# A change to a kernel

A Trainium2 kernel in raw Bass for eight cores. Each change is traced through the code before it is run; then its result is given, and at the end why.

## The inputs

From the reference program:

~~~python
kernel_name = 'mk_seq_postln_d1_jaxref_2048_e5bb43'
def setup_inputs(seed: int = 0):
    np.random.seed(seed)
    _w = jnp.asarray
    def _L0_attn_setup():
        import jax, jax.numpy as jnp
        import numpy as np
        H, KVH, DH = (16, 4, 128)
        EPS = 1e-08
        def _rmsnorm(t, gamma):
            ms = jnp.mean(t * t, axis=-1, keepdims=True)
            return t * jax.lax.rsqrt(ms + EPS) * gamma
        key = jax.random.key(seed)
        ks = jax.random.split(key, 5)
        d = H * DH
        kv_d = KVH * DH
        x = jax.random.normal(ks[0], (2, 2048, d), dtype=jnp.float32)
        Wq = jax.random.normal(ks[1], (d, d), dtype=jnp.float32) * d ** (-0.5)
        Wk = jax.random.normal(ks[2], (d, kv_d), dtype=jnp.float32) * d ** (-0.5)
        Wv = jax.random.normal(ks[3], (d, kv_d), dtype=jnp.float32) * d ** (-0.5)
        Wo = jax.random.normal(ks[4], (d, d), dtype=jnp.float32) * d ** (-0.5)
        q_gamma = jnp.ones((DH,), dtype=jnp.float32)
        k_gamma = jnp.ones((DH,), dtype=jnp.float32)
        return {'x': x, 'Wq': Wq, 'Wk': Wk, 'Wv': Wv, 'Wo': Wo, 'q_gamma': q_gamma, 'k_gamma': k_gamma}
    _L0_attn_in = _L0_attn_setup()
    def _L0_ffn_setup():
        import jax, jax.numpy as jnp
        import numpy as np
        DIM_IN = 2048
        DIM_HIDDEN = 8192
        key = jax.random.key(seed)
        k_x, k_g, k_u, k_d = jax.random.split(key, 4)
        s_in = 1.0 / np.sqrt(DIM_IN)
        s_hid = 1.0 / np.sqrt(DIM_HIDDEN)
        x = jax.random.normal(k_x, (4, 2048, DIM_IN), dtype=jnp.float32)
        w_gate = jax.random.uniform(k_g, (DIM_HIDDEN, DIM_IN), jnp.float32, -s_in, s_in)
        w_up = jax.random.uniform(k_u, (DIM_HIDDEN, DIM_IN), jnp.float32, -s_in, s_in)
        w_down = jax.random.uniform(k_d, (DIM_IN, DIM_HIDDEN), jnp.float32, -s_hid, s_hid)
        return {'x': x, 'w_gate': w_gate, 'w_up': w_up, 'w_down': w_down}
    _L0_ffn_in = _L0_ffn_setup()
    _d = {
        "L0_attn_x": _L0_attn_in["x"],
        "L0_attn_Wq": _L0_attn_in["Wq"],
        "L0_attn_Wk": _L0_attn_in["Wk"],
        "L0_attn_Wv": _L0_attn_in["Wv"],
        "L0_attn_Wo": _L0_attn_in["Wo"],
        "L0_attn_q_gamma": _L0_attn_in["q_gamma"],
        "L0_attn_k_gamma": _L0_attn_in["k_gamma"],
        "L0_ffn_w_gate": _L0_ffn_in["w_gate"],
        "L0_ffn_w_up": _L0_ffn_in["w_up"],
        "L0_ffn_w_down": _L0_ffn_in["w_down"],
    }
    _x0 = _d["L0_attn_x"]
    _d["L0_attn_x"] = jax.random.normal(jax.random.fold_in(jax.random.key(seed), 1), (2, 4096, 2048), dtype=_x0.dtype)
    del _x0
    return _d
~~~

## The kernel

This version passes the check below.

~~~python
import numpy as np
from contextlib import ExitStack
import concourse.bass as bass
import concourse.mybir as mybir
from concourse.bass_utils import run_bass_kernel_spmd
F32 = mybir.dt.float32
F16 = mybir.dt.float16
BF16 = mybir.dt.bfloat16
AX = mybir.AxisListType.X
OP = mybir.AluOpType
ACT = mybir.ActivationFunctionType
B, S, D = 2, 4096, 2048
H, KVH, DH = 16, 4, 128
HID = 8192
NT = 8
NKT = S // 128
NH = NT * H
EPS_RMS = 1e-8
EPS_LN = 1e-5
BIG = 3.0e38
PRING = 12288
TRING = 16384
def item(i):
    hg, s = i // 32, i // 4 % 8
    return hg, s, 7 - s, 4 * hg + i % 4
CH = []
NCH = []
for _i in range(NH):
    _nb = item(_i)[2] + 1
    _kb, _c = 0, 0
    while _kb < _nb:
        _w = 1 if (_nb - _kb) % 2 else 2
        CH.append((_i, _c, _kb, _w))
        _kb += _w
        _c += 1
    NCH.append(_c)
NC = len(CH)
LASTC = [max(n for n in range(NC) if CH[n][0] == i) for i in range(NH)]
MORE = [sum(NCH[j] > 2 for j in range(i + 1)) for i in range(NH)]
PTC = [sum(NCH[j] for j in range(i % 4, i + 1, 4)) for i in range(NH)]
MANY = [sum(NCH[j] > 1 for j in range(i + 1)) for i in range(NH)]
QN = 384
QD = []
_blk = 0
for _n in range(NC):
    _blk += CH[_n][3]
    _prev = QD[-1] if QD else 0
    QD.append(min(QN, int(QN * _blk / (576 * 0.96)), _prev // 16 * 16 + 16))
TM = []
for _n in range(NC):
    _q = QD[_n] - (QD[_n - 1] if _n else 0)
    _w = CH[_n][3]
    TM.append((TM[-1] if TM else 0.0) + (_w * 0.432 + 0.884 * _q if QD[_n] < QN else _w * 0.9))
def upto(times):
    return [sum(t <= TM[n] for t in times) for n in range(NC)]
def span(table, n):
    return range(table[n - 1] if n else 0, table[n])
def when_q(m):
    return TM[min(n for n in range(NC) if QD[n] >= m)]
TEND = [TM[LASTC[i]] for i in range(NH)]
NORM = upto([t + 4.0 for t in TEND])
PV0 = [0]
PVT = []
for _p in range(NH // 2):
    _k = 4 * (item(2 * _p)[2] + 1)
    _len = TEND[2 * _p + 1] - (TEND[2 * _p - 1] if _p else 0.0)
    for _j in range(_k):
        _t = TEND[2 * _p + 1] + (18.0 if _p < 52 else 13.0) + 0.6 * _len * _j / _k
        PVT.append(max(_t, PVT[-1] + (1.5 if _j == 0 else 0.0) if PVT else 0.0))
    PV0.append(PV0[-1] + _k)
VD = upto(PVT)
ZEV = [sum(PV0[p + 1] <= v for p in range(NH // 2)) for v in VD]
QEV = upto([when_q(16 * (u + 1)) for u in range(24)])
XLD = upto([when_q(16 * (u + 1)) + 0.3 for u in range(24)])
_qn = []
for _u in range(24):
    for _j in range(6):
        _qn.append(max(when_q(16 * (_u + 1)) + 5.0 + 1.2 * _j, _qn[-1] if _qn else 0.0))
QNORM = upto(_qn)
QSQ = upto([when_q(16 * (u + 1)) + 2.5 for u in range(24)])
QTR = upto([_qn[6 * u + 5] + 1.0 for u in range(24)])
WPLACE = [0, 1, 2, 3, 4, 0, 1, 2, 3, 5, 6, 4, 0, 1, 2, 3]
WNTH = [WPLACE[:k + 1].count(WPLACE[k]) for k in range(16)]
WFREE = {11: 29, 12: 30, 13: 31, 14: 32, 15: 61}
WQL = upto([60.0, TEND[31] + 20.0, TEND[31] + 50.0, when_q(4 * WFREE[11]) + 0.3,
            TEND[63] + 20.0, TEND[63] + 45.0, TEND[63] + 70.0, when_q(4 * WFREE[15]) + 0.3])
_t3 = TEND[95]
WOL = upto([_t3 + 16.0 + 12.0 * k for k in range(8)])
WOC = upto([_t3 + 16.0 + 12.0 * (k // 4) + 9.0 + 0.8 * (k % 4) for k in range(32)])
FLD = upto([when_q(QN) + 0.3 + 8.0 * k for k in range(5)])
def ring(sizes, cap):
    offs, olds, cur = [], [], 0
    for k, w in enumerate(sizes):
        if cur + w > cap:
            cur = 0
        old = [j for j in range(max(0, k - 40), k)
               if offs[j] < cur + w and cur < offs[j] + sizes[j]]
        live = []
        for j in old:
            if not any(offs[m] < offs[j] + sizes[j] and offs[j] < offs[m] + sizes[m]
                       and offs[m] <= max(offs[j], cur) and
                       offs[m] + sizes[m] >= min(offs[j] + sizes[j], cur + w)
                       for m in range(j + 1, k)):
                live.append(j)
        offs.append(cur)
        olds.append(live)
        cur += w
    return offs, olds
POFF, POLD = ring([512 * (item(i)[2] + 1) for i in range(NH)], PRING)
TOFF, TOLD = ring([1024 * (item(2 * p)[2] + 1) for p in range(NH // 2)], TRING)
def build_program():
    nc = bass.Bass("TRN2", target_bir_lowering=False,
                   dynamic_dma_scratch_size=2048)
    def inp(name, shape):
        return nc.dram_tensor(name, shape, F32, kind="ExternalInput").ap()
    xkv_d = inp("xkv", [8, 4, 128, 4, 512])
    xa_d = inp("xa", [8, 128, 2, 1024])
    xt_d = inp("xt", [NT, 128, 16, 128])
    xq_d = inp("xq", [NT, 128, D])
    wq_d = inp("wq", [16, 128, 4, 512])
    wkv_d = inp("wkv", [8, 128, 2, 1024])
    wo_d = inp("wo", [2, 8, 128, 2, 1024])
    wg_d = inp("wg", [64, 128, 16, 128])
    wu_d = inp("wu", [64, 128, 16, 128])
    wd_d = inp("wd", [64, 128, 4, 512])
    gq_d = inp("gq", [128, DH])
    gk_d = inp("gk", [128, DH])
    mask_d = inp("mask", [128, 512])
    eye_d = nc.inline_tensor(np.eye(128, dtype=np.float32), "eye").ap()
    out_d = nc.dram_tensor("out", [NT * 128, D], F32, kind="ExternalOutput").ap()
    TE, VE, SE, SY, GP = nc.tensor, nc.vector, nc.scalar, nc.sync, nc.gpsimd
    AT_C = 2176
    AT_QZ = AT_C + 3072
    AT_KV = AT_QZ + 32768
    AT_WQ = AT_KV + 65536
    AT_P = AT_WQ + 40960
    AT_XT = AT_P + 24576
    AT_PT = AT_XT + 16384
    AT_EX = AT_PT + 32768
    def at(name, shape, dtype, offset):
        return nc.alloc_sbuf_tensor_at(name, shape, dtype, offset=offset)
    gq = at("gq_s", [128, DH], F32, AT_C)
    gk = at("gk_s", [128, DH], F32, AT_C + 512)
    half = at("half", [128, 4], F32, AT_C + 1024)
    one = at("one", [128, 4], F32, AT_C + 1056)
    mx = at("mx", [128, 8, 4], F32, AT_C + 1088)
    el = at("el", [128, 8, 4], F32, AT_C + 1216)
    ww = at("ww", [128, 8, 4], F32, AT_C + 1344)
    jw = at("jw", [128, 8, 4], F32, AT_C + 1472)
    mm = at("mm", [128, 8], F32, AT_C + 1600)
    ll = at("ll", [128, 8], F32, AT_C + 1632)
    rl = at("rl", [128, 8], F32, AT_C + 1664)
    qs = at("qs", [128, 2, 4], F32, AT_C + 1696)
    qe = at("qe", [128, 2, 4], F32, AT_C + 1728)
    qr = at("qr", [128, 2, 4], F32, AT_C + 1760)
    ks = at("ks", [128, 2, 4], F32, AT_C + 2304)
    ke = at("ke", [128, 2, 4], F32, AT_C + 2336)
    kr = at("kr", [128, 2, 4], F32, AT_C + 2368)
    sa = at("sa", [128, 8, 2], F32, AT_C + 2400)
    sm = at("sm", [128, 8], F32, AT_C + 2464)
    nm = at("nm", [128, 8], F32, AT_C + 2496)
    sv = at("sv", [128, 8], F32, AT_C + 2528)
    se = at("se", [128, 8], F32, AT_C + 2560)
    rs = at("rs", [128, 8], F32, AT_C + 2592)
    sb = at("sb", [128, 8, 4], F32, AT_C + 2624)
    sc = at("sc", [128, 8, 2], F32, AT_C + 2752)
    qz = at("qz", [128, H, 1024], F16, AT_QZ)
    kv = at("kv", [128, KVH, 8192], F16, AT_KV)
    wqr = [at(f"wqr{i}", [128, 4, 512], F32, AT_WQ + 8192 * i if i < 5 else
              AT_KV + 8192 * (i - 5)) for i in range(7)]
    mask32 = at("mask32", [128, 512], F32, AT_EX)
    mask = at("mask_s", [128, 512], BF16, AT_EX + 2048)
    idm32 = at("idm32", [128, 128], F32, AT_EX + 3072)
    idm = at("idm", [128, 128], BF16, AT_EX + 3584)
    q16 = [at(f"q16_{i}", [128, 512], F16, AT_EX + 8192 + 1024 * i) for i in range(2)]
    def sem(name):
        return nc.alloc_semaphore(name)
    d_gam = sem("d_gam")
    d_mask = sem("d_mask")
    s_mask = sem("s_mask")
    s_one = sem("s_one")
    s_half = sem("s_half")
    s_gneg = sem("s_gneg")
    d_wq = [sem(f"d_wq{i}") for i in range(7)]
    d_qt = [sem(f"d_qt{i}") for i in range(2)]
    d_kt = [sem(f"d_kt{i}") for i in range(2)]
    d_xt = [sem(f"d_xt{i}") for i in range(2)]
    s_vev = sem("s_vev")
    s_qn = sem("s_qn")
    s_qsq = sem("s_qsq")
    s_qeps = sem("s_qeps")
    s_qr = sem("s_qr")
    s_qsc = sem("s_qsc")
    def square_q(u, src):
        p = u % 2
        if u >= 2:
            SE.wait_ge(d_qt[p], 16 * (u // 2))
            SE.wait_ge(s_qeps, u - 1)
        for j in range(4):
            sq = SE.activation(q16[p][:, 128 * j:128 * (j + 1)],
                               src[:, 128 * j:128 * (j + 1)], ACT.Square,
                               accum_out=qs[:, p, j:j + 1])
        sq.then_inc(s_qsq, 1)
    def normalise_q(j, u, src):
        p = u % 2
        if j == 0:
            GP.wait_ge(s_qsq, u + 1)
            GP.tensor_scalar(qe[:, p, :], qs[:, p, :], 1.0, DH * EPS_RMS,
                             OP.mult, OP.add).then_inc(s_qeps, 1)
            GP.wait_ge(s_qeps, u + 1)
            GP.tensor_tensor(qr[:, p, :], qe[:, p, :], half[:], op=OP.pow).then_inc(s_qr, 1)
        elif j < 5:
            if j == 1:
                GP.wait_ge(s_qr, u + 1)
            h = j - 1
            GP.tensor_scalar(src[:, 128 * h:128 * (h + 1)], src[:, 128 * h:128 * (h + 1)],
                             qr[:, p, h:h + 1], None, OP.mult).then_inc(s_qsc, 1)
        else:
            GP.wait_ge(s_qsc, 4 * u + 4)
            GP.tensor_tensor(q16[p][:].rearrange("p (a b) -> p a b", a=4),
                             src[:].rearrange("p (a b) -> p a b", a=4),
                             gq[:].unsqueeze(1).broadcast_to([128, 4, DH]),
                             op=OP.mult).then_inc(s_qn, 1)
    def transpose_q(u, hg, s):
        SY.wait_ge(s_qn, u + 1)
        SY.dma_start_transpose(qz[:, 4 * hg:4 * hg + 4, 128 * s:128 * (s + 1)],
                               q16[u % 2][:]).then_inc(d_qt[u % 2], 16)
    xs = [at(f"xs{i}", [128, 2, 1024], F32, (AT_XT if i < 2 else AT_P) + 8192 * (i % 2))
          for i in range(4)]
    x16 = [at(f"x16_{i}", [128, 16, 512], F16, AT_XT if i == 0 else AT_P) for i in range(2)]
    wkv = at("wkv_s", [128, 16, 1024], F16, AT_PT)
    stg = [at(f"stg{i}", [128, 2048], F32, AT_QZ + 8192 + 8192 * i) for i in range(3)]
    q32a = [at(f"q32a{i}", [128, 512], F32,
               (AT_WQ + 3 * 8192 if i < 4 else AT_P + 16384) + 2048 * (i % 4)) for i in range(8)]
    sqk = at("sqk", [128, 512], F32, AT_EX + 4096)
    k16 = [at(f"k16_{i}", [128, 512], F16, AT_EX + 6144 + 1024 * i) for i in range(2)]
    psa = nc.psum_tensor("psa", [128, 8, 512], F32)
    pa = psa.__enter__()
    d_a0 = [sem(f"d_a0_{i}") for i in range(2)]
    d_xa = [sem(f"d_xa{i}") for i in range(4)]
    d_stg = [sem(f"d_stg{i}") for i in range(3)]
    s_wkvc = sem("s_wkvc")
    s_xc = sem("s_xc")
    s_qa = sem("s_qa")
    s_qaev = sem("s_qaev")
    s_qaes = sem("s_qaes")
    s_kvmm = sem("s_kvmm")
    s_ksq = sem("s_ksq")
    s_kred = sem("s_kred")
    s_keps = sem("s_keps")
    s_kr = sem("s_kr")
    s_kn = sem("s_kn")
    def load_stage(m):
        if m >= 3:
            k = m - 3
            if k < 8:
                SE.wait_ge(s_wkvc, k + 1)
            else:
                SE.wait_ge(s_xc, k - 7)
        if m < 8:
            SE.dma_start(stg[m % 3][:], wkv_d[m].rearrange("p a b -> p (a b)")
                         ).then_inc(d_stg[m % 3], 16)
        else:
            SE.dma_start(stg[m % 3][:],
                         xkv_d[(m - 8) // 4, (m - 8) % 4].rearrange("p a b -> p (a b)")
                         ).then_inc(d_stg[m % 3], 16)
    def cast_x(k):
        kb, c = k // 4, k % 4
        VE.wait_ge(d_stg[(k + 8) % 3], 16 * ((k + 8) // 3 + 1))
        if kb < 2 and c == 0:
            VE.wait_ge(s_qa, 6 if kb == 0 else 8)
        if kb >= 2 and c == 0:
            VE.wait_ge(s_kvmm, 4 * (kb - 1))
        VE.tensor_copy(x16[kb % 2][:, 4 * c:4 * c + 4, :],
                       stg[(k + 8) % 3][:]).then_inc(s_xc, 1)
    def front_sync():
        for dc in range(2):
            SY.dma_start(wqr[0][:, dc, :], wq_d[0, :, dc, :]).then_inc(d_a0[dc], 16)
            SY.dma_start(xs[0][:, dc, :], xa_d[0, :, dc, :]).then_inc(d_a0[dc], 16)
        SY.dma_start(wqr[0][:, 2:4, :], wq_d[0, :, 2:4, :]).then_inc(d_wq[0], 16)
        SY.dma_start(xs[1][:], xa_d[1]).then_inc(d_xa[1], 16)
        SY.dma_start(gq[:], gq_d).then_inc(d_gam, 16)
        SY.dma_start(gk[:], gk_d).then_inc(d_gam, 16)
        for b in range(2, 8):
            if b % 2 == 0:
                SY.dma_start(wqr[b // 2][:], wq_d[b // 2]).then_inc(d_wq[b // 2], 16)
            if b >= 4:
                SY.wait_ge(s_qa, b - 3)
            SY.dma_start(xs[b % 4][:], xa_d[b]).then_inc(d_xa[b % 4], 16)
        SY.dma_start(mask32[:], mask_d).then_inc(d_mask, 16)
        SY.dma_start(idm32[:], eye_d).then_inc(d_mask, 16)
        for kt in range(NKT):
            SY.wait_ge(s_kn, kt + 1)
            SY.dma_start_transpose(kv[:, :, 128 * kt:128 * (kt + 1)],
                                   k16[kt % 2][:]).then_inc(d_kt[kt % 2], 16)
            if kt < 8:
                transpose_q(kt, 0, kt)
    def front_scalar():
        SE.wait_ge(d_a0[1], 32)
        for m in range(3):
            load_stage(m)
        for m in range(8):
            SE.wait_ge(d_stg[m % 3], 16 * (m // 3 + 1))
            SE.copy(wkv[:, 2 * m:2 * m + 2, :], stg[m % 3][:]).then_inc(s_wkvc, 1)
            load_stage(m + 3)
        for m in range(11, 15):
            load_stage(m)
        SE.wait_ge(s_qa, 8)
        for j in range(4, 8):
            SE.copy(q32a[j][:], pa[:, j, :]).then_inc(s_qaes, 1)
        for kt in range(NKT):
            SE.wait_ge(s_kvmm, kt + 1)
            if kt >= 1:
                SE.wait_ge(s_kred, kt)
            SE.activation(sqk[:], pa[:, 2 * (kt % 4), :], ACT.Square).then_inc(s_ksq, 1)
            SE.copy(kv[:, :, 4096 + 128 * kt:4096 + 128 * (kt + 1)],
                    pa[:, 2 * (kt % 4) + 1, :]).then_inc(s_vev, 1)
            if kt < 8:
                if kt < 4:
                    SE.wait_ge(s_qaev, kt + 1)
                else:
                    SE.wait_ge(s_qaes, kt - 3)
                square_q(kt, q32a[kt])
            if 15 + kt < 40:
                load_stage(15 + kt)
            if kt in (9, 13, 17, 21):
                b = 4 + (kt - 9) // 4
                SE.dma_start(wqr[WPLACE[b]][:], wq_d[b]).then_inc(d_wq[WPLACE[b]], 16)
            if kt in (28, 29):
                SE.dma_start(xt[kt - 28][:], xt_d[kt - 28]).then_inc(d_xt[kt - 28], 16)
    def front_vector():
        VE.memset(half[:], -0.5).then_inc(s_half, 1)
        VE.memset(one[:], -1.0).then_inc(s_one, 1)
        VE.wait_ge(d_gam, 32)
        VE.tensor_scalar(gq[:], gq[:], -1.0, None, op0=OP.mult).then_inc(s_gneg, 1)
        for k in range(4):
            cast_x(k)
        VE.wait_ge(d_mask, 32)
        VE.tensor_copy(mask[:], mask32[:])
        VE.tensor_copy(idm[:], idm32[:]).then_inc(s_mask, 1)
        VE.wait_ge(s_qa, 8)
        for j in range(4):
            VE.tensor_copy(q32a[j][:], pa[:, j, :]).then_inc(s_qaev, 1)
        for kt in range(NKT):
            if 4 + kt < 32:
                cast_x(4 + kt)
            p = kt % 2
            VE.wait_ge(s_ksq, kt + 1)
            VE.tensor_reduce(ks[:, p, :], sqk[:].rearrange("p (a b) -> p a b", a=4),
                             axis=AX, op=OP.add).then_inc(s_kred, 1)
            VE.wait_ge(s_kr, kt + 1)
            if kt >= 2:
                VE.wait_ge(d_kt[p], 16 * (kt // 2))
            for h in range(4):
                ap = VE.scalar_tensor_tensor(k16[p][:, 128 * h:128 * (h + 1)],
                                             pa[:, 2 * (kt % 4), 128 * h:128 * (h + 1)],
                                             kr[:, p, h:h + 1], gk[:],
                                             op0=OP.mult, op1=OP.mult)
            ap.then_inc(s_kn, 1)
    def front_gpsimd():
        GP.wait_ge(s_half, 1)
        GP.wait_ge(s_one, 1)
        GP.wait_ge(s_gneg, 1)
        for kt in range(NKT):
            p = kt % 2
            GP.wait_ge(s_kred, kt + 1)
            GP.tensor_scalar(ke[:, p, :], ks[:, p, :], 1.0 / DH, EPS_RMS,
                             OP.mult, OP.add).then_inc(s_keps, 1)
            GP.wait_ge(s_keps, kt + 1)
            GP.tensor_tensor(kr[:, p, :], ke[:, p, :], half[:], op=OP.pow).then_inc(s_kr, 1)
            if kt < 8:
                for j in range(6):
                    normalise_q(j, kt, q32a[kt])
    def front_tensor():
        for dc in range(16):
            b = dc // 2
            if dc < 2:
                TE.wait_ge(d_a0[dc], 32)
            if dc == 2:
                TE.wait_ge(d_wq[0], 16)
            if dc >= 4 and dc % 4 == 0:
                TE.wait_ge(d_wq[dc // 4], 16)
            if dc >= 2 and dc % 2 == 0:
                TE.wait_ge(d_xa[b % 4], 16 * (b // 4 + (0 if b == 4 else 1)))
            for s in range(NT):
                mq = TE.matmul(pa[:, s, :], xs[b % 4][:, dc % 2, 128 * s:128 * (s + 1)],
                               wqr[dc // 4][:, dc % 4, :], start=(dc == 0), stop=(dc == 15))
            if dc % 2 == 1:
                mq.then_inc(s_qa, 1)
        for kt in range(NKT):
            kb, j, o = kt // 4, kt % 4, 2 * (kt % 4)
            if j == 0:
                TE.wait_ge(s_xc, 4 * (kb + 1))
            if kt == 0:
                TE.wait_ge(s_wkvc, 8)
                TE.wait_ge(s_qaev, 2)
            if kt == 1:
                TE.wait_ge(s_qaev, 4)
            if kt == 2:
                TE.wait_ge(s_qaes, 2)
            if kt == 3:
                TE.wait_ge(s_qaes, 4)
            if kt >= 4:
                TE.wait_ge(s_kn, kt - 3)
                TE.wait_ge(s_vev, kt - 3)
            for dc in range(16):
                TE.matmul(pa[:, o, :], x16[kb % 2][:, dc, 128 * j:128 * (j + 1)],
                          wkv[:, dc, 0:512], start=(dc == 0), stop=(dc == 15))
                mk = TE.matmul(pa[:, o + 1, :], x16[kb % 2][:, dc, 128 * j:128 * (j + 1)],
                               wkv[:, dc, 512:1024], start=(dc == 0), stop=(dc == 15))
            mk.then_inc(s_kvmm, 1)
    xt = [at(f"xt{i}", [128, 16, 128], F32, AT_XT + 8192 * i) for i in range(2)]
    front_sync()
    front_scalar()
    front_vector()
    front_gpsimd()
    front_tensor()
    psa.__exit__(None, None, None)
    pr = at("pr", [128, PRING], F16, AT_P)
    pt = at("pt", [128, TRING], F16, AT_PT)
    q32 = [at(f"q32_{i}", [128, 512], F32, AT_EX + 4096 + 2048 * i) for i in range(2)]
    f = at("f", [128, NT, D], F32, AT_WQ)
    woa = at("woa", [128, 16, 1024], F16, AT_KV)
    wob = at("wob", [128, 16, 1024], F16, AT_KV + 32768)
    wst = [at(f"wst{i}", [128, 2048], F32, AT_KV + 32768 + 8192 * i) for i in range(2)]
    ctx_c = ExitStack()
    pss = [ctx_c.enter_context(nc.psum_tensor(f"pss{i}", [128, 1024], F32)) for i in range(3)]
    psv = ctx_c.enter_context(nc.psum_tensor("psv", [128, 512], F32))
    psq = ctx_c.enter_context(nc.psum_tensor("psq", [128, 512], F32))
    d_pt = [sem(f"d_pt{i}") for i in range(4)]
    d_wst = [sem(f"d_wst{i}") for i in range(2)]
    d_f = [sem(f"d_f{i}") for i in range(8)]
    s_sc = sem("s_sc")
    s_min = sem("s_min")
    s_mm = sem("s_mm")
    s_exp = sem("s_exp")
    s_ww = sem("s_ww")
    s_ll = sem("s_ll")
    s_jw = sem("s_jw")
    s_jv = sem("s_jv")
    s_rl = sem("s_rl")
    s_nrm = sem("s_nrm")
    s_pv = sem("s_pv")
    s_zev = sem("s_zev")
    s_qb = sem("s_qb")
    s_qe = sem("s_qe")
    s_woa = sem("s_woa")
    def q_matmul(m):
        u, dc = m // 16, m % 16
        idx = 4 * (1 + u // 8) + dc // 4
        if dc == 0:
            TE.wait_ge(d_xt[u % 2], 16 * (u // 2 + 1))
            if u == 0:
                TE.wait_ge(s_kn, NKT)
                TE.wait_ge(s_vev, NKT)
            if u > 0:
                TE.wait_ge(s_qe, u)
        if dc % 4 == 0 and u % 8 == 0:
            TE.wait_ge(d_wq[WPLACE[idx]], 16 * WNTH[idx])
        mq = TE.matmul(psq[:], xt[u % 2][:, dc, :], wqr[WPLACE[idx]][:, dc % 4, :],
                       start=(dc == 0), stop=(dc == 15))
        if dc % 4 == 3:
            mq.then_inc(s_qb, 1)
    def v_matmul(v):
        p = max(q for q in range(NH // 2) if PV0[q] <= v)
        kt = v - PV0[p]
        hg, s, g, _ = item(2 * p)
        if kt == 0:
            TE.wait_ge(d_pt[2 * p % 4], 16 * PTC[2 * p])
            TE.wait_ge(d_pt[(2 * p + 1) % 4], 16 * PTC[2 * p + 1])
            if p > 0:
                TE.wait_ge(s_zev, p)
            else:
                TE.wait_ge(s_vev, NKT)
        mv = TE.matmul(psv[:, 0:256], kv[:, hg, 4096 + 128 * kt:4096 + 128 * (kt + 1)],
                       pt[:, TOFF[p] + 256 * kt:TOFF[p] + 256 * (kt + 1)],
                       start=(kt == 0), stop=(kt == 4 * g + 3))
        if kt == 4 * g + 3:
            mv.then_inc(s_pv, 1)
    def joint_tensor():
        TE.wait_ge(s_mask, 1)
        for n in range(NC):
            i, c, kb, nb = CH[n]
            hg, s, g, h = item(i)
            if n < 3:
                TE.wait_ge(s_kn, NKT - 3 + n)
                TE.wait_ge(s_vev, NKT - 3 + n)
            if n == 3:
                TE.wait_ge(s_kn, NKT)
                TE.wait_ge(s_vev, NKT)
            if n >= 3:
                TE.wait_ge(s_exp, n - 2)
            if i == 0:
                TE.wait_ge(d_kt[0], 32 * (kb + nb))
                TE.wait_ge(d_kt[1], 32 * (kb + nb))
            if c == 0 and i % 4 == 0:
                TE.wait_ge(d_qt[i // 4 % 2], 16 * (i // 8 + 1))
            for j in range(nb):
                diagonal = kb + j == g
                ms = TE.matmul(pss[n % 3][:, 512 * j:512 * (j + 1)],
                               qz[:, h, 128 * s:128 * (s + 1)],
                               kv[:, hg, 512 * (kb + j):512 * (kb + j + 1)],
                               start=True, stop=not diagonal)
                if diagonal:
                    ms = TE.matmul(pss[n % 3][:, 512 * j:512 * (j + 1)], idm[:], mask[:],
                                   start=False, stop=True)
            ms.then_inc(s_sc, 1)
            for v in span(VD, n):
                v_matmul(v)
            for m in span(QD, n):
                q_matmul(m)
        for v in range(VD[-1], PV0[-1]):
            v_matmul(v)
    def normalise_p(i):
        g = item(i)[2]
        VE.wait_ge(s_rl, i + 1)
        o = POFF[i]
        for n in range(LASTC[i] - NCH[i] + 1, LASTC[i] + 1):
            _, c, kb, nb = CH[n]
            sl = pr[:, o + 512 * kb:o + 512 * (kb + nb)]
            if NCH[i] > 1:
                VE.tensor_scalar(sl, sl, ww[:, i % 8, c:c + 1], rl[:, i % 8:i % 8 + 1],
                                 op0=OP.mult, op1=OP.mult).then_inc(s_nrm, 1)
            else:
                VE.tensor_scalar(sl, sl, rl[:, i % 8:i % 8 + 1], None,
                                 op0=OP.mult).then_inc(s_nrm, 1)
    def values_out(p):
        hg, s, g, h = item(2 * p)
        SE.wait_ge(s_pv, p + 1)
        SE.copy(qz[:, h:h + 2, 128 * s:128 * (s + 1)], psv[:, 0:256]).then_inc(s_zev, 1)
    def joint_vector():
        for n in range(NC):
            i, c, kb, nb = CH[n]
            k = i % 8
            last = c == NCH[i] - 1
            VE.wait_ge(s_sc, n + 1)
            VE.tensor_reduce(mx[:, k, c:c + 1], pss[n % 3][:, 0:512 * nb],
                             axis=AX, op=OP.min).then_inc(s_min, 1)
            if last:
                if c > 0:
                    VE.wait_ge(s_min, n + 1)
                    VE.tensor_reduce(mm[:, k:k + 1], mx[:, k, 0:c + 1],
                                     axis=AX, op=OP.min).then_inc(s_mm, 1)
            for j in span(NORM, n):
                normalise_p(j)
        for j in range(NORM[-1], NH):
            normalise_p(j)
    def joint_scalar():
        for n in range(NC):
            i, c, kb, nb = CH[n]
            k = i % 8
            for p in span(ZEV, n):
                values_out(p)
            for u in span(QEV, n):
                SE.wait_ge(s_qb, 4 * (u + 1))
                if u >= 2:
                    SE.wait_ge(s_qn, 8 + u - 1)
                SE.copy(q32[u % 2][:], psq[:]).then_inc(s_qe, 1)
            if c == 0:
                for j in POLD[i]:
                    SE.wait_ge(d_pt[j % 4], 16 * PTC[j])
            SE.wait_ge(s_min, n + 1)
            SE.activation(pr[:, POFF[i] + 512 * kb:POFF[i] + 512 * (kb + nb)],
                          pss[n % 3][:, 0:512 * nb], ACT.Exp, bias=mx[:, k, c:c + 1],
                          scale=-1.0, accum_out=el[:, k, c:c + 1]).then_inc(s_exp, 1)
            if c > 0 and c == NCH[i] - 1:
                SE.wait_ge(s_mm, MANY[i])
                SE.activation(ww[:, k, 0:c + 1], mx[:, k, 0:c + 1], ACT.Exp,
                              bias=mm[:, k:k + 1], scale=-1.0).then_inc(s_ww, 1)
            for u in span(QSQ, n):
                SE.wait_ge(s_qe, u + 1)
                square_q(8 + u, q32[u % 2])
            for u in span(XLD, n):
                if u + 2 < 24:
                    SE.dma_start(xt[u % 2][:], xt_d[(u + 2) % 8]).then_inc(d_xt[u % 2], 16)
            for w in span(WQL, n):
                idx = 8 + w
                if idx == 10:
                    SE.wait_ge(s_pv, 16)
                if idx > 10:
                    SE.wait_ge(s_qb, WFREE[idx])
                SE.dma_start(wqr[WPLACE[idx]][:], wq_d[idx]).then_inc(d_wq[WPLACE[idx]], 16)
            for w in span(WOL, n):
                if w >= 2:
                    SE.wait_ge(s_woa, 4 * (w - 1))
                if w == 1:
                    SE.wait_ge(s_pv, 48)
                SE.dma_start(wst[w % 2][:], wo_d[0, w].rearrange("p a b -> p (a b)")
                             ).then_inc(d_wst[w % 2], 16)
            for s in span(FLD, n):
                if s == 0:
                    SE.wait_ge(s_qb, 96)
                SE.dma_start(f[:, s, :], xq_d[s]).then_inc(d_f[s], 16)
        for s in range(FLD[-1], 5):
            SE.dma_start(f[:, s, :], xq_d[s]).then_inc(d_f[s], 16)
        for p in range(ZEV[-1], NH // 2):
            values_out(p)
    def joint_gpsimd():
        for n in range(NC):
            i, c, kb, nb = CH[n]
            k = i % 8
            if c == NCH[i] - 1:
                if c > 0:
                    GP.wait_ge(s_ww, MANY[i])
                    GP.tensor_tensor(jw[:, k, 0:c + 1], ww[:, k, 0:c + 1], el[:, k, 0:c + 1],
                                     op=OP.mult).then_inc(s_jw, 1)
                    GP.wait_ge(s_jw, MANY[i])
                    if c == 3:
                        GP.tensor_tensor(jw[:, k, 0:2], jw[:, k, 0:2], jw[:, k, 2:4],
                                         op=OP.add).then_inc(s_jv, 1)
                    if c == 2:
                        GP.tensor_tensor(jw[:, k, 0:1], jw[:, k, 0:1], jw[:, k, 2:3],
                                         op=OP.add).then_inc(s_jv, 1)
                    if c >= 2:
                        GP.wait_ge(s_jv, MORE[i])
                    GP.tensor_tensor(ll[:, k:k + 1], jw[:, k, 0:1], jw[:, k, 1:2],
                                     op=OP.add).then_inc(s_ll, 1)
                    GP.wait_ge(s_ll, MANY[i])
                    GP.tensor_tensor(rl[:, k:k + 1], ll[:, k:k + 1], one[:, 0:1],
                                     op=OP.pow).then_inc(s_rl, 1)
                else:
                    GP.wait_ge(s_exp, n + 1)
                    GP.tensor_tensor(rl[:, k:k + 1], el[:, k, 0:1], one[:, 0:1],
                                     op=OP.pow).then_inc(s_rl, 1)
            for m in span(QNORM, n):
                normalise_q(m % 6, 8 + m // 6, q32[m // 6 % 2])
            for m in span(WOC, n):
                w, j = m // 4, m % 4
                if j == 0:
                    GP.wait_ge(d_wst[w % 2], 16 * (w // 2 + 1))
                GP.tensor_copy(woa[:, 2 * w + j // 2, 512 * (j % 2):512 * (j % 2 + 1)],
                               wst[w % 2][:, 512 * j:512 * (j + 1)]).then_inc(s_woa, 1)
    def transpose_p(i):
        p = i // 2
        g = item(i)[2]
        if i % 2 == 0 and TOLD[p]:
            SY.wait_ge(s_pv, max(TOLD[p]) + 1)
        if i >= 4:
            SY.wait_ge(d_pt[i % 4], 16 * PTC[i - 4])
        dst = pt[:, TOFF[p]:TOFF[p] + 1024 * (g + 1)].rearrange(
            "p (k h q) -> p k h q", h=2, q=128)
        for n in range(LASTC[i] - NCH[i] + 1, LASTC[i] + 1):
            _, c, kb, nb = CH[n]
            SY.wait_ge(s_nrm, n + 1)
            SY.dma_start_transpose(dst[:, 4 * kb:4 * (kb + nb), i % 2, :],
                                   pr[:, POFF[i] + 512 * kb:POFF[i] + 512 * (kb + nb)]
                                   ).then_inc(d_pt[i % 4], 16)
    def joint_sync():
        SY.wait_ge(s_vev, NKT)
        for n in range(NC):
            for i in span(NORM, n):
                transpose_p(i)
            for u in span(QTR, n):
                transpose_q(8 + u, 1 + u // 8, u % 8)
        for i in range(NORM[-1], NH):
            transpose_p(i)
    joint_sync()
    joint_scalar()
    joint_vector()
    joint_gpsimd()
    joint_tensor()
    ctx_c.close()
    yT = at("yT", [128, 16, 1024], F16, AT_PT)
    ost = [at(f"ost{i}", [128, 2048], F32, AT_PT + 8192 * i) for i in range(4)]
    y16 = [at(f"y16_{i}", [128, D], F16, AT_EX + 4096 * i) for i in range(2)]
    fst = [at(f"fst{i}", [128, 2048], F32, AT_KV + 8192 * i) for i in range(4)]
    wg16 = [at(f"wg16_{i}", [128, 16, 128], F16, AT_XT + 8192 * i) for i in range(2)]
    wu16 = [at(f"wu16_{i}", [128, 16, 128], F16, AT_XT + 8192 * i + 4096) for i in range(2)]
    ctx_d = ExitStack()
    pso = [ctx_d.enter_context(nc.psum_tensor(f"pso{i}", [128, 1024], F32)) for i in range(4)]
    d_ost = [sem(f"d_ost{i}") for i in range(4)]
    d_yt = [sem(f"d_yt{i}") for i in range(2)]
    d_fst = [sem(f"d_fst{i}") for i in range(4)]
    s_wob = sem("s_wob")
    s_o = sem("s_o")
    s_or = sem("s_or")
    s_sum = sem("s_sum")
    s_nm = sem("s_nm")
    s_var = sem("s_var")
    s_veps = sem("s_veps")
    s_rs = sem("s_rs")
    s_y = sem("s_y")
    s_y16 = sem("s_y16")
    s_wc = sem("s_wc")
    s_wdc = sem("s_wdc")
    def place_gu(n, up):
        return (2 * n if n < 2 else 3 * n - 1) + up
    def place_d(q):
        return 3 * q + 4 if q < 62 else 190 + q - 62
    ORDER = {}
    for _m in range(64):
        ORDER[place_gu(_m, 0)] = (wg_d, _m)
        ORDER[place_gu(_m, 1)] = (wu_d, _m)
        ORDER[place_d(_m)] = (wd_d, _m)
    def load_ffn(k):
        if k >= 4:
            kind, m = ORDER[k - 4]
            if kind is wd_d:
                SY.wait_ge(s_wdc, m + 1)
            else:
                SY.wait_ge(s_wc, 2 * m + (2 if kind is wu_d else 1))
        kind, m = ORDER[k]
        SY.dma_start(fst[k % 4][:], kind[m].rearrange("p a b -> p (a b)")
                     ).then_inc(d_fst[k % 4], 16)
    def cast_gu(n):
        if n >= 2:
            SE.wait_ge(s_up, n - 1)
        for up in range(2):
            k = place_gu(n, up)
            SE.wait_ge(d_fst[k % 4], 16 * (k // 4 + 1))
            SE.copy((wu16 if up else wg16)[n % 2][:], fst[k % 4][:]).then_inc(s_wc, 1)
    def out_sync():
        SY.wait_ge(s_pv, 64)
        for b in range(4):
            SY.dma_start(ost[b][:], wo_d[1, b].rearrange("p a b -> p (a b)")
                         ).then_inc(d_ost[b], 16)
        for j in range(4):
            SY.wait_ge(d_pt[j], 16 * PTC[NH - 4 + j])
        for s in range(5, 8):
            SY.dma_start(f[:, s, :], xq_d[s]).then_inc(d_f[s], 16)
        for b in range(4, 8):
            SY.wait_ge(s_wob, b - 3)
            SY.dma_start(ost[b % 4][:], wo_d[1, b].rearrange("p a b -> p (a b)")
                         ).then_inc(d_ost[b % 4], 16)
        SY.wait_ge(s_o, 8)
        for k in range(4):
            load_ffn(k)
        SY.wait_ge(s_wob, 8)
        for s in range(NT):
            SY.wait_ge(s_y16, s + 1)
            SY.dma_start_transpose(yT[:, :, 128 * s:128 * (s + 1)],
                                   y16[s % 2][:]).then_inc(d_yt[s % 2], 16)
            if s >= 4:
                load_ffn(s)
    def out_tensor():
        TE.wait_ge(s_woa, 32)
        for s in range(NT):
            TE.wait_ge(s_zev, 2 * (24 + s) + 2)
            if s == 0:
                TE.wait_ge(s_exp, NC)
            if s == 3:
                TE.wait_ge(s_zev, 64)
            if s >= 4:
                TE.wait_ge(s_or, s - 3)
            for h in range(H):
                for j in range(2):
                    mo = TE.matmul(pso[s % 4][:, 512 * j:512 * (j + 1)],
                                   qz[:, h, 128 * s:128 * (s + 1)],
                                   woa[:, h, 512 * j:512 * (j + 1)],
                                   start=(h == 0), stop=(h == H - 1))
            mo.then_inc(s_o, 1)
        TE.wait_ge(s_wob, 8)
        for s in range(NT):
            TE.wait_ge(s_or, 8 + s - 3)
            for h in range(H):
                for j in range(2):
                    mo = TE.matmul(pso[s % 4][:, 512 * j:512 * (j + 1)],
                                   qz[:, h, 128 * s:128 * (s + 1)],
                                   wob[:, h, 512 * j:512 * (j + 1)],
                                   start=(h == 0), stop=(h == H - 1))
            mo.then_inc(s_o, 1)
    def out_vector():
        for a in range(2):
            for s in range(NT):
                sl = f[:, s, 1024 * a:1024 * (a + 1)]
                VE.wait_ge(s_o, 8 * a + s + 1)
                if a == 0:
                    VE.wait_ge(d_f[s], 16)
                VE.scalar_tensor_tensor(sl, sl, 2.0, pso[s % 4][:], op0=OP.mult, op1=OP.add,
                                        accum_out=sa[:, s, a:a + 1]).then_inc(s_or, 1)
                if a == 1:
                    VE.wait_ge(s_rs, s + 1)
                    VE.tensor_scalar(f[:, s, :], f[:, s, :], nm[:, s:s + 1], rs[:, s:s + 1],
                                     op0=OP.add, op1=OP.mult).then_inc(s_y, 1)
    def out_gpsimd():
        for s in range(NT):
            GP.wait_ge(s_or, 8 + s + 1)
            GP.tensor_tensor(sm[:, s:s + 1], sa[:, s, 0:1], sa[:, s, 1:2],
                             op=OP.add).then_inc(s_sum, 1)
            GP.wait_ge(s_sum, s + 1)
            GP.tensor_scalar(nm[:, s:s + 1], sm[:, s:s + 1], -1.0 / D, 0.0,
                             OP.mult, OP.add).then_inc(s_nm, 1)
            GP.wait_ge(s_var, s + 1)
            GP.tensor_scalar(se[:, s:s + 1], sv[:, s:s + 1], 1.0 / D, EPS_LN,
                             OP.mult, OP.add).then_inc(s_veps, 1)
            GP.wait_ge(s_veps, s + 1)
            GP.tensor_tensor(rs[:, s:s + 1], se[:, s:s + 1], half[:, 0:1],
                             op=OP.pow).then_inc(s_rs, 1)
    def out_scalar():
        SE.wait_ge(s_pv, 64)
        for b in range(8):
            SE.wait_ge(d_ost[b % 4], 16 * (b // 4 + 1))
            SE.copy(wob[:, 2 * b:2 * b + 2, :], ost[b % 4][:]).then_inc(s_wob, 1)
        for s in range(NT):
            SE.wait_ge(s_nm, s + 1)
            if s >= 2:
                SE.wait_ge(d_yt[s % 2], 16 * (s // 2))
            SE.activation(y16[s % 2][:], f[:, s, :], ACT.Square, bias=nm[:, s:s + 1],
                          accum_out=sv[:, s:s + 1]).then_inc(s_var, 1)
            if s in (2, 4):
                cast_gu((s - 2) // 2)
            SE.wait_ge(s_y, s + 1)
            SE.copy(y16[s % 2][:], f[:, s, :]).then_inc(s_y16, 1)
    s_up = sem("s_up")
    out_sync()
    out_scalar()
    out_vector()
    out_gpsimd()
    out_tensor()
    ctx_d.close()
    gated = at("gated", [128, 16, 1024], F16, AT_QZ)
    wd16 = [at(f"wd16_{i}", [128, 8, 512], F16, AT_KV + 32768 + 8192 * i if i < 4 else AT_EX)
            for i in range(5)]
    gsil = at("gsil", [128, 1024], F16, AT_EX + 8192)
    jf = at("jf", [128, D], F32, AT_XT)
    ctx_e = ExitStack()
    psg = [ctx_e.enter_context(nc.psum_tensor("psg0", [128, 1024], F32))]
    psu = [ctx_e.enter_context(nc.psum_tensor("psu0", [128, 1024], F32))]
    psg.append(ctx_e.enter_context(nc.psum_tensor("psg1", [128, 1024], F32)))
    psu.append(ctx_e.enter_context(nc.psum_tensor("psu1", [128, 1024], F32)))
    d_out = [sem(f"d_out{i}") for i in range(2)]
    s_gate = sem("s_gate")
    s_silu = sem("s_silu")
    s_mult = sem("s_mult")
    s_down = sem("s_down")
    s_facc = sem("s_facc")
    s_fsum = sem("s_fsum")
    s_fsm = sem("s_fsm")
    s_fnm = sem("s_fnm")
    s_fvar = sem("s_fvar")
    s_feps = sem("s_feps")
    s_frs = sem("s_frs")
    s_fo = sem("s_fo")
    def banks(n):
        return n % 2 if n < 8 else 0
    def psd(m):
        return (psg if m % 4 < 2 else psu)[1][:, 512 * (m % 2):512 * (m % 2 + 1)]
    def ffn_sync():
        for k in range(8, 192):
            load_ffn(k)
        for t in range(NT):
            SY.wait_ge(s_fo, t + 1)
            SY.dma_start(out_d[128 * (7 - t):128 * (8 - t), :], f[:, t, :]
                         ).then_inc(d_out[t % 2], 16)
        SY.wait_ge(d_out[0], 64)
        SY.wait_ge(d_out[1], 64)
    def ffn_scalar():
        for n in range(64):
            if 2 <= n + 1 < 64:
                cast_gu(n + 1)
            SE.wait_ge(s_gate, n + 1)
            if n > 0:
                SE.wait_ge(s_mult, n)
            SE.activation(gsil[:], psg[banks(n)][:], ACT.Silu).then_inc(s_silu, 1)
        SE.wait_ge(s_up, 64)
        for t in range(NT):
            SE.wait_ge(s_fnm, t + 1)
            SE.activation(jf[:], f[:, t, :], ACT.Square, bias=nm[:, t:t + 1],
                          accum_out=sv[:, t:t + 1]).then_inc(s_fvar, 1)
    def project(ps, w16, n, a):
        for dc in range(16):
            mp = TE.matmul(ps[:, 512 * a:512 * (a + 1)], w16[n % 2][:, dc, :],
                           yT[:, dc, 512 * a:512 * (a + 1)], start=(dc == 0), stop=(dc == 15))
        return mp
    def down(m, e, d, t):
        if m >= 4:
            TE.wait_ge(s_facc, m - 3)
        for j in range(8):
            md = TE.matmul(psd(m), gated[:, (8 * e + j) % 16, 128 * t:128 * (t + 1)],
                           wd16[(4 * e + d) % 5][:, j, :], start=(j == 0), stop=(j == 7))
        md.then_inc(s_down, 1)
    def ffn_tensor():
        TE.wait_ge(s_or, 16)
        TE.wait_ge(d_yt[0], 32)
        TE.wait_ge(d_yt[1], 32)
        TE.wait_ge(s_wc, 2)
        project(psg[0], wg16, 0, 0)
        project(psu[0], wu16, 0, 0)
        TE.wait_ge(s_wc, 4)
        project(psg[1], wg16, 1, 0)
        project(psu[1], wu16, 1, 0)
        TE.wait_ge(d_yt[0], 64)
        TE.wait_ge(d_yt[1], 64)
        project(psg[0], wg16, 0, 1).then_inc(s_gate, 1)
        project(psu[0], wu16, 0, 1).then_inc(s_up, 1)
        project(psg[1], wg16, 1, 1).then_inc(s_gate, 1)
        project(psu[1], wu16, 1, 1).then_inc(s_up, 1)
        for n in range(2, 64):
            p = banks(n)
            prev = n - 2 if n <= 8 else n - 1
            TE.wait_ge(s_wc, 2 * n + 2)
            TE.wait_ge(s_silu, prev + 1)
            project(psg[p], wg16, n, 0)
            project(psg[p], wg16, n, 1).then_inc(s_gate, 1)
            TE.wait_ge(s_mult, prev + 1)
            project(psu[p], wu16, n, 0)
            project(psu[p], wu16, n, 1).then_inc(s_up, 1)
            if n >= 8:
                e, d = n // 8 - 1, n % 8 // 2
                TE.wait_ge(s_mult, 8 * e + 8)
                TE.wait_ge(s_wdc, 2 * (4 * e + d) + 2)
                for t in range(4):
                    down(4 * (n - 8) + t, e, d, 4 * (n % 2) + t)
        TE.wait_ge(s_mult, 64)
        TE.wait_ge(s_wdc, 64)
        for t in range(NT):
            for d in range(4):
                down(224 + 4 * t + d, 7, d, t)
    def cast_d(q):
        k, blk = place_d(q), q // 2
        VE.wait_ge(d_fst[k % 4], 16 * (k // 4 + 1))
        if blk == 4 and q % 2 == 0:
            VE.wait_ge(d_yt[0], 64)
            VE.wait_ge(d_yt[1], 64)
        VE.tensor_copy(wd16[blk % 5][:, 4 * (q % 2):4 * (q % 2) + 4, :],
                       fst[k % 4][:]).then_inc(s_wdc, 1)
    def ffn_vector():
        VE.wait_ge(s_o, 16)
        for n in range(64):
            cast_d(n)
            VE.wait_ge(s_silu, n + 1)
            VE.wait_ge(s_up, n + 1)
            VE.tensor_mul(gated[:, n % 16, :], gsil[:], psu[banks(n)][:]).then_inc(s_mult, 1)
            if n >= 8:
                d = n % 8 // 2
                for t in range(4):
                    m = 4 * (n - 8) + t
                    sl = f[:, 4 * (n % 2) + t, 512 * d:512 * (d + 1)]
                    VE.wait_ge(s_down, m + 1)
                    VE.tensor_add(sl, sl, psd(m)).then_inc(s_facc, 1)
        for t in range(NT):
            for d in range(4):
                m = 224 + 4 * t + d
                sl = f[:, t, 512 * d:512 * (d + 1)]
                VE.wait_ge(s_down, m + 1)
                VE.scalar_tensor_tensor(sl, sl, 1.0, psd(m), op0=OP.mult, op1=OP.add,
                                        accum_out=sb[:, t, d:d + 1]).then_inc(s_facc, 1)
                if d == 2 and t > 0:
                    last_norm(t - 1)
        last_norm(NT - 1)
    def last_norm(t):
        VE.wait_ge(s_frs, t + 1)
        VE.tensor_scalar(f[:, t, :], f[:, t, :], nm[:, t:t + 1], rs[:, t:t + 1],
                         op0=OP.add, op1=OP.mult).then_inc(s_fo, 1)
    def ffn_gpsimd():
        for t in range(NT):
            GP.wait_ge(s_facc, 224 + 4 * t + 4)
            GP.tensor_tensor(sc[:, t, :], sb[:, t, 0:2], sb[:, t, 2:4],
                             op=OP.add).then_inc(s_fsum, 1)
            GP.wait_ge(s_fsum, t + 1)
            GP.tensor_tensor(sm[:, t:t + 1], sc[:, t, 0:1], sc[:, t, 1:2],
                             op=OP.add).then_inc(s_fsm, 1)
            GP.wait_ge(s_fsm, t + 1)
            GP.tensor_scalar(nm[:, t:t + 1], sm[:, t:t + 1], -1.0 / D, 0.0,
                             OP.mult, OP.add).then_inc(s_fnm, 1)
            GP.wait_ge(s_fvar, t + 1)
            GP.tensor_scalar(se[:, t:t + 1], sv[:, t:t + 1], 1.0 / D, EPS_LN,
                             OP.mult, OP.add).then_inc(s_feps, 1)
            GP.wait_ge(s_feps, t + 1)
            GP.tensor_tensor(rs[:, t:t + 1], se[:, t:t + 1], half[:, 0:1],
                             op=OP.pow).then_inc(s_frs, 1)
    ffn_sync()
    ffn_scalar()
    ffn_vector()
    ffn_gpsimd()
    ffn_tensor()
    ctx_e.close()
    return nc
def kernel(L0_attn_x, L0_attn_Wq, L0_attn_Wk, L0_attn_Wv, L0_attn_Wo,
           L0_attn_q_gamma, L0_attn_k_gamma,
           L0_ffn_w_gate, L0_ffn_w_up, L0_ffn_w_down):
    def arr(a):
        return np.asarray(a, dtype=np.float32)
    def lay(a, shape, order):
        return np.ascontiguousarray(a.reshape(shape).transpose(order))
    x = arr(L0_attn_x)
    wq = lay(arr(L0_attn_Wq), (4, 4, 128, 4, 512), (3, 0, 2, 1, 4)).reshape(16, 128, 4, 512)
    wkv = np.concatenate([arr(L0_attn_Wk), arr(L0_attn_Wv)], axis=1)
    wkv = lay(wkv, (8, 2, 128, 1024), (0, 2, 1, 3))
    wo = lay(arr(L0_attn_Wo), (8, 2, 128, 2, 1024), (3, 0, 2, 1, 4))
    wg = lay(arr(L0_ffn_w_gate), (64, 128, 16, 128), (0, 3, 2, 1))
    wu = lay(arr(L0_ffn_w_up), (64, 128, 16, 128), (0, 3, 2, 1))
    wd = lay(arr(L0_ffn_w_down), (4, 512, 8, 2, 4, 128), (2, 0, 3, 5, 4, 1)
             ).reshape(64, 128, 4, 512)
    gq = np.ascontiguousarray(np.broadcast_to(arr(L0_attn_q_gamma), (128, DH)))
    gk = np.ascontiguousarray(np.broadcast_to(arr(L0_attn_k_gamma), (128, DH)))
    xkv = [lay(x[b], (8, 512, 4, 4, 128), (0, 2, 4, 3, 1)) for b in range(B)]
    in_maps = []
    metas = []
    for c in range(8):
        b = c % 2
        tpos = [4 * (7 - s) + c // 2 for s in range(NT)]
        rows = np.stack([x[b][128 * t:128 * (t + 1)] for t in tpos])
        xa = lay(rows, (1024, 8, 2, 128), (1, 3, 2, 0))
        xt = lay(rows, (NT, 128, 16, 128), (0, 3, 2, 1))
        mask = np.where(np.arange(512)[None, :] <= 128 * (c // 2) + np.arange(128)[:, None],
                        0.0, BIG).astype(np.float32)
        in_maps.append({
            "xkv": xkv[b], "xa": xa, "xt": xt, "xq": rows,
            "wq": wq, "wkv": wkv, "wo": wo, "wg": wg, "wu": wu, "wd": wd,
            "gq": gq, "gk": gk, "mask": mask,
        })
        metas.append((b, tpos))
    nc = build_program()
    res = run_bass_kernel_spmd(nc, in_maps, core_ids=list(range(8)))
    out = np.empty((B, S, D), dtype=np.float32)
    for c in range(8):
        b, tpos = metas[c]
        o = res.results[c]["out"]
        for s in range(NT):
            t = tpos[s]
            out[b, 128 * t:128 * (t + 1), :] = o[128 * (7 - s):128 * (8 - s), :]
    return out
~~~

## The check

Each version is built for the chip and then run in the instruction-level simulator with its race detector on. The run must end, and the outputs must be finite and agree with the reference within bounds. A version can fail by a data race, a semaphore race, a deadlock, NaN or inf, wrong values, a read of memory that it has not written, or a refusal by the build. The simulator fills memory that was never written with NaN and refuses most reads of bytes that still belong to an earlier tile.

## Change 1, to the kernel above

~~~diff
--- before.py
+++ after.py
@@ -18,7 +18,7 @@
 EPS_RMS = 1e-8
 EPS_LN = 1e-5
 BIG = 3.0e38
-PRING = 12288
+PRING = 16384
 TRING = 16384
 def item(i):
     hg, s = i // 32, i // 4 % 8
@@ -79,15 +79,16 @@
 QNORM = upto(_qn)
 QSQ = upto([when_q(16 * (u + 1)) + 2.5 for u in range(24)])
 QTR = upto([_qn[6 * u + 5] + 1.0 for u in range(24)])
-WPLACE = [0, 1, 2, 3, 4, 0, 1, 2, 3, 5, 6, 4, 0, 1, 2, 3]
+WPLACE = [0, 1, 2, 3, 0, 1, 2, 3, 4, 5, 0, 1, 2, 3, 0, 1]
 WNTH = [WPLACE[:k + 1].count(WPLACE[k]) for k in range(16)]
-WFREE = {11: 29, 12: 30, 13: 31, 14: 32, 15: 61}
-WQL = upto([60.0, TEND[31] + 20.0, TEND[31] + 50.0, when_q(4 * WFREE[11]) + 0.3,
-            TEND[63] + 20.0, TEND[63] + 45.0, TEND[63] + 70.0, when_q(4 * WFREE[15]) + 0.3])
+WFREE = {10: 29, 11: 30, 12: 31, 13: 32, 14: 63, 15: 64}
+WQL = upto([TEND[31] + 20.0, TEND[31] + 40.0, when_q(4 * WFREE[10]) + 0.3,
+            when_q(4 * WFREE[11]) + 0.3, TEND[63] + 20.0, TEND[63] + 45.0,
+            when_q(4 * WFREE[14]) + 0.3, when_q(4 * WFREE[15]) + 0.3])
 _t3 = TEND[95]
-WOL = upto([_t3 + 16.0 + 12.0 * k for k in range(8)])
-WOC = upto([_t3 + 16.0 + 12.0 * (k // 4) + 9.0 + 0.8 * (k % 4) for k in range(32)])
-FLD = upto([when_q(QN) + 0.3 + 8.0 * k for k in range(5)])
+WOL = upto([_t3 + 16.0 + 15.0 * k for k in range(8)])
+WOC = upto([_t3 + 16.0 + 15.0 * (k // 4) + 9.0 + 0.8 * (k % 4) for k in range(32)])
+FLD = upto([when_q(QN) + 0.3 + 8.0 * k for k in range(4)])
 def ring(sizes, cap):
     offs, olds, cur = [], [], 0
     for k, w in enumerate(sizes):
@@ -166,8 +167,8 @@
     sc = at("sc", [128, 8, 2], F32, AT_C + 2752)
     qz = at("qz", [128, H, 1024], F16, AT_QZ)
     kv = at("kv", [128, KVH, 8192], F16, AT_KV)
-    wqr = [at(f"wqr{i}", [128, 4, 512], F32, AT_WQ + 8192 * i if i < 5 else
-              AT_KV + 8192 * (i - 5)) for i in range(7)]
+    wqr = [at(f"wqr{i}", [128, 4, 512], F32, AT_WQ + 8192 * i if i < 4 else
+              AT_KV + 8192 * (i - 4)) for i in range(6)]
     mask32 = at("mask32", [128, 512], F32, AT_EX)
     mask = at("mask_s", [128, 512], BF16, AT_EX + 2048)
     idm32 = at("idm32", [128, 128], F32, AT_EX + 3072)
@@ -325,6 +326,8 @@
                 load_stage(15 + kt)
             if kt in (9, 13, 17, 21):
                 b = 4 + (kt - 9) // 4
+                if b == 7:
+                    SE.wait_ge(s_qn, 8)
                 SE.dma_start(wqr[WPLACE[b]][:], wq_d[b]).then_inc(d_wq[WPLACE[b]], 16)
             if kt in (28, 29):
                 SE.dma_start(xt[kt - 28][:], xt_d[kt - 28]).then_inc(d_xt[kt - 28], 16)
@@ -416,7 +419,7 @@
     front_gpsimd()
     front_tensor()
     psa.__exit__(None, None, None)
-    pr = at("pr", [128, PRING], F16, AT_P)
+    pr = at("pr", [128, PRING], F16, AT_P - 8192)
     pt = at("pt", [128, TRING], F16, AT_PT)
     q32 = [at(f"q32_{i}", [128, 512], F32, AT_EX + 4096 + 2048 * i) for i in range(2)]
     f = at("f", [128, NT, D], F32, AT_WQ)
@@ -575,9 +578,9 @@
                     SE.dma_start(xt[u % 2][:], xt_d[(u + 2) % 8]).then_inc(d_xt[u % 2], 16)
             for w in span(WQL, n):
                 idx = 8 + w
-                if idx == 10:
+                if idx == 8:
                     SE.wait_ge(s_pv, 16)
-                if idx > 10:
+                if idx >= 10:
                     SE.wait_ge(s_qb, WFREE[idx])
                 SE.dma_start(wqr[WPLACE[idx]][:], wq_d[idx]).then_inc(d_wq[WPLACE[idx]], 16)
             for w in span(WOL, n):
@@ -591,7 +594,7 @@
                 if s == 0:
                     SE.wait_ge(s_qb, 96)
                 SE.dma_start(f[:, s, :], xq_d[s]).then_inc(d_f[s], 16)
-        for s in range(FLD[-1], 5):
+        for s in range(FLD[-1], 4):
             SE.dma_start(f[:, s, :], xq_d[s]).then_inc(d_f[s], 16)
         for p in range(ZEV[-1], NH // 2):
             values_out(p)
@@ -716,7 +719,7 @@
                          ).then_inc(d_ost[b], 16)
         for j in range(4):
             SY.wait_ge(d_pt[j], 16 * PTC[NH - 4 + j])
-        for s in range(5, 8):
+        for s in range(4, 8):
             SY.dma_start(f[:, s, :], xq_d[s]).then_inc(d_f[s], 16)
         for b in range(4, 8):
             SY.wait_ge(s_wob, b - 3)
~~~

### Trace

1. Hunks in diff order.
 - `PRING` 12288 → 16384: `POFF`, `POLD`.
 - `WPLACE`, `WFREE`, `WQL`: places and load times of the sixteen Wq pieces, so also `WNTH` and `d_wq`. `WOL`/`WOC` step 12 → 15. `FLD` 5 → 4 entries.
 - `wqr`: seven buffers → six; places 4 and 5 now lie at `AT_KV` and `AT_KV + 8192`.
 - `front_scalar`: at b == 7, `SE.wait_ge(s_qn, 8)` is added.
 - `pr` moves to `AT_P - 8192`.
 - `joint_scalar`: the `s_pv` 16 wait moves to idx 8; the `s_qb` wait now covers idx >= 10; the leftover f loop ends at 4.
 - `out_sync` loads f for s = 4..7.

2. Addresses. AT_KV = 38016, AT_WQ = 103552, AT_P = 144512, AT_XT = 169088. `wqr[0..3]` covers 103552..136320. `pr` starts at 136320 and takes 32768 bytes, ending at 169088, exactly AT_XT. `f[:, s]` lies at 103552 + 8192*s, so s = 0..3 sit on `wqr[0..3]` and s = 4..7 sit on `pr`. The split of the f loads matches this.

3. Front loads: b = 4, 5, 6, 7 go to places 0, 1, 2, 3 at kt 9, 13, 17, 21. The Activation queue has already passed `SE.wait_ge(s_qa, 8)`, so the first projection has finished reading all four. Place 3 is also `q32a[0..3]` (AT_WQ + 24576). Could the DMA overwrite q rows still in use? The last reader is the `q16` multiply that increments `s_qn`; eight increments cover u = 0..7. The squares on Activation precede these through `s_qsq`, and the evacuations through `s_qaev`. The added wait closes it. It cannot hang: normalisation u = 7 and its inputs are issued around kt = 7 and need nothing from kt 21.

4. First writes of `pr`. Bytes 136320..144512 were old `wqr[4]`, which has no front user now. The rest covers `x16[1]`, `xs[2..3]` and `q32a[4..7]`. The first Exp follows `SE.wait_ge(s_kvmm, 32)` in the kt loop, so the x16 reads are finished; `q32a` is finished by the new `s_qn` wait.

5. Are the counts of the new places right? `WPLACE` is 0 1 2 3 / 0 1 2 3 / 4 5 0 1 / 2 3 0 1. `WNTH` for idx 4..7 is 2 each, for 8 and 9 it is 1, for 10 and 11 it is 3, for 12 and 13 it is 3, for 14 and 15 it is 4. Each `d_wq` gets 16 per load, place 0 taking its first 16 from columns 2:4. Each reload is issued after the earlier piece's readers, whose own waits consumed the previous count.
 - idx 10 replaces idx 4, last read at u = 7, dc 0..3: the 29th `s_qb`. idx 11 replaces 5: 30th. idx 12 replaces 6: 31. idx 13 replaces 7: 32.
 - idx 14 replaces 10, last read at u = 15, dc 8..11: 63. idx 15 replaces 11: 64. `WFREE` agrees throughout.

6. idx 8 and 9 land on head 0's keys and values. Keys: this point follows Exps beyond TEND[31], and `s_min` comes from `s_sc`, so the head-group-0 score matmuls are complete; the Trainium skill's TensorE page has matmuls completing in program order. Values: `s_pv` 16 means pairs 0..15 are finished, and idx 9 follows on the same queue.

7. Can the earlier `s_pv` 16 wait, now near TEND[31] + 20, hang? About 0.694 q matmuls go with a block, so a one-block chunk is modelled at about 1.05. Pairs 12 and 13 have two blocks per item, 14 and 15 one. Pair 13's last value matmul falls near TEND[31] + 16.0; pair 14 starts 1.5 later, near 17.5; pair 15 near 19.0, all four together. These are placed before the wait's chunk n. They need `s_zev` 15, from `values_out(14)`, which Activation issues at the top of an iteration no later than n. The probability transposes of items 30 and 31 depend on work placed near TEND + 4. Tensor also needs only `s_exp` n - 2, so it may run three chunks past n while Activation waits. No cycle.

8. `WQL` is unsorted: when_q(116) is about TEND[31] + 24, earlier than + 40. `upto` only counts, so idx 8, 9, 10, 11 go out near +20, +24, +30, +40. The `s_qb` 29 and 30 counts are placed near +24 and +30, so both waits can be met. u = 8 begins at m = 128, near +42, and needs idx 11 only at m = 140. Later, idx 12 to 15 go out near TEND[63] + 20, +45, +78, +84; m = 256 is near +84, m = 264 near +96, m = 268 near +100. Each load is queued ahead of its reader.

9. Ring. Sizes reach 4096 elements, so offsets end at 16384 at most. The 40-item window exceeds the items two laps can hold, about 19 at the small end. `POLD` now names older items, hence looser waits. Did the tighter waits also protect `el`, `ww`, `mx` and `rl`, which repeat every 8 items? With one-block items, even 24 blocks reach back more than 8 items, so another chain must do it. Activation waits `s_min` n + 1; Vector's reduce follows `normalise_p` of items placed by TEND + 4, which waits `s_rl`. Item i - 8 ended at least seven items earlier, more than 4. That chain does not involve the ring.

10. Wo. wst[1] covers head 2's values; w = 1 still waits `s_pv` 48. Reuse waits `s_woa` 4*(w - 1), matching four copies per piece. `woa` covers `wqr[4..5]`, last read before `s_qb` 64, which Activation has already waited for before issuing any wst DMA, and Pool waits on that DMA. Does the stretched `WOC` still fit, as no loop finishes leftovers? The last copy is at t3 + 16 + 105 + 9 + 2.4 = t3 + 132.4. From block 432 to 576, about 84 q matmuls at 0.884, 121 blocks at 0.432 and 23 at 0.9 give about 147. All 32 are issued, so `s_woa` 32 is reached.

11. f. s = 0..3 follow `s_qb` 96 on Activation. s = 4..7 on SP follow the four `d_pt` waits for the last items; with the per-item chain on i - 4, every read of `pr` is finished, and the Exps and scalings precede those. Vector waits each `d_f[s]` at 16, now from one issuer per s.

12. Weighing: the riskiest new accesses are the idx 7 load over `q32a`, closed by `SE.wait_ge(s_qn, 8)`, and the idx 8/9 loads over head 0, closed by `s_sc` through `s_min` and by `SE.wait_ge(s_pv, 16)`. The schedule lists leave a modest margin for that wait, plus three chunks of slack. No fault stands; a pass is forecast.

Verdict before the run: it passes the check (chance of passing: 88 in 100).

### Result

The version passed the check. It also gave the right result on a Trainium2 chip.

## Why change 1 passed

A near version failed with a data race:

~~~text
RaceCondition: Single-core race (core 0)
WRITE(wob_2290) without proper synchronization with prior op WRITE(wst1_2292) that updates d_wst1 to 64, but this WRITE only waited on d_wst1 >= 48. The prior op is SDMA packets on HWDGE queue of Activation (qActDynamicHW) engines 0,1,2,3,4,5,6,7,8,9,10,11,12,13,14,15 (#85 on engine 0).
Prior Instruction I-4743 : ACT DMACopy out=[dt.float32@wst1_2292_set:[[2048, 128], [1, 2048]]] in=[dt.float32@wo_set+1835008:[[2048, 128], [1, 2048]]] queue=qActDynamicHW mode=Copy oob_is_err=True cce_op=AluOpType.bypass single_packet=False ant_dge_precooked=True  update:S[d_wst1]+=16
[cut]
~~~

From that version to this one:

~~~diff
--- before.py
+++ after.py
@@ -83,10 +83,10 @@
 WNTH = [WPLACE[:k + 1].count(WPLACE[k]) for k in range(16)]
 WFREE = {10: 29, 11: 30, 12: 31, 13: 32, 14: 63, 15: 64}
-WQL = upto([TEND[31] + 15.0, TEND[31] + 35.0, when_q(4 * WFREE[10]) + 0.3,
+WQL = upto([TEND[31] + 20.0, TEND[31] + 40.0, when_q(4 * WFREE[10]) + 0.3,
             when_q(4 * WFREE[11]) + 0.3, TEND[63] + 20.0, TEND[63] + 45.0,
             when_q(4 * WFREE[14]) + 0.3, when_q(4 * WFREE[15]) + 0.3])
 _t3 = TEND[95]
-WOL = upto([_t3 + 16.0 + 18.0 * k for k in range(8)])
-WOC = upto([_t3 + 16.0 + 18.0 * (k // 4) + 9.0 + 0.8 * (k % 4) for k in range(32)])
+WOL = upto([_t3 + 16.0 + 15.0 * k for k in range(8)])
+WOC = upto([_t3 + 16.0 + 15.0 * (k // 4) + 9.0 + 0.8 * (k % 4) for k in range(32)])
 FLD = upto([when_q(QN) + 0.3 + 8.0 * k for k in range(4)])
 def ring(sizes, cap):
~~~

The pass rests on fixed placement lists. `joint_gpsimd` emits the copies of `wst` only through `span(WOC, n)` and has no leftover loop.

From `_t3` to the last chunk the model gives about 146.8. With step 15 the last copy is placed at 16 + 105 + 9 + 2.4 = 132.4, so all 32 are issued. They precede the last items' `s_rl` on Pool. That chain runs through `s_nrm`, `d_pt` and `s_pv` to `SE.wait_ge(s_pv, 64)`, ahead of the first `wob` write on the bytes of `wst`.

In the near version, with step 18, the last load falls at 16 + 126 = 142 and is issued, while its copies start at 151 and never are. The message fits: source offset 1835008 is 7 * 262144, so w = 7; its DMA raises `d_wst1` to 64, yet the write of `wob` is ordered only after 48, piece 5. The rule, from code and message: before the bytes that a DMA wrote are rewritten, the rewrite must be ordered after that DMA's completion, and a wait on an earlier count of its semaphore does not give that.

Moving 15 to 20 removes no fault by count. `values_out(14)` is placed near + 16.55 and the wait at + 15; both fall in the chunk that ends near + 16.64, where `values_out` stands first. The near run also went past this wait to the `wob` write that it reports.

The trace in hindsight. The forecast was right. Step 10 decided it: "about 147" against "t3 + 132.4" recounts to 146.8 and 132.4; its parts are 83 q matmuls, 120 blocks at 0.432 and 24 at 0.9, not 84, 121 and 23. It tied the copies only to `s_woa` 32 and did not follow them to the `wob` writes.

Step 7: its three times come from the average of 0.694 q matmuls for each block, but the cap at 96 gives each of the last four blocks one q matmul, 1.316 in all. Pair 13's last value matmul falls near 14.6, pair 14 runs from 16.1 to 16.6, and pair 15 from 18.05 to 19.2, so not "all four together". The last three of pair 15 lie in the wait's own chunk, not before it; Tensor can issue them while Activation waits.

Step 8: "m = 268 near +100" recounts to about 102.

Step 12: "plus three chunks of slack" does not cover `values_out(14)`, which Activation itself must run before its wait; only pair 15's matmuls have that slack.

The pass settles that the `s_pv` 16 wait is met and that the `q32a` and head 0 overwrites are ordered.

To carry over. When instructions are placed by a modelled time list without a leftover loop, compare the last entry with the last chunk's time, for each load and for the copy that consumes it. Then follow that copy to whatever next rewrites the staging bytes.
